# A change to a kernel

A Trainium2 kernel in raw Bass. Each change is traced through the code before it is run; then its result is given, and at the end why.

## The inputs

From the reference program:

~~~python
kernel_name = 'mk_prb_d2_jaxref_r8_d1d3a8'
~~~

The reference program's inputs, by name, type and shape:

~~~text
L0_attn_x: float32 [4, 1024, 128]
L0_attn_WQ: float32 [128, 128]
L0_attn_WK: float32 [128, 128]
L0_attn_WO: float32 [128, 128]
L0_attn_Winv: float32 [128, 128]
L0_attn_U_b: float32 [128, 64]
L0_attn_V_b: float32 [128, 64]
L0_attn_W_b: float32 [128, 64]
L0_attn_bias_b: float32 [128]
L0_attn_U_t: float32 [128, 64]
L0_attn_V_t: float32 [128, 64]
L0_attn_W_t: float32 [128, 64]
L0_attn_X_t: float32 [128, 64]
L0_attn_bias_t: float32 [128]
L0_attn_alpha_bi: float32 []
L0_attn_alpha_tri: float32 []
L0_ffn_W1: float32 [8, 128, 512]
L0_ffn_b1: float32 [8, 512]
L0_ffn_W2: float32 [8, 256, 128]
L0_ffn_b2: float32 [8, 128]
L0_ffn_Wr: float32 [128, 8]
L0_ffn_br: float32 [8]
L1_attn_c_attn_w: float32 [128, 384]
L1_attn_c_attn_b: float32 [384]
L1_attn_c_proj_w: float32 [128, 128]
L1_attn_c_proj_b: float32 [128]
L1_ffn_w_freq_real: float32 [128, 128]
L1_ffn_w_freq_imag: float32 [128, 128]
L1_ffn_bias: float32 [128]
~~~

## The kernel

This version passes the check below. Parts that the changes do not touch are left out, as marked.

~~~python
from contextlib import ExitStack
import numpy as np
import concourse.bass as bass
from concourse import mybir
F32 = mybir.dt.float32
F32R = mybir.dt.float32r
ALU = mybir.AluOpType
ACT = mybir.ActivationFunctionType
AX = mybir.AxisListType
B, T, D, R = 4, 1024, 128, 64
P = 128
NT = B * T // P
TB = T // P
C = 512
NC = B * T // C
E, HF = 8, 256
NH, HD = 16, 8
HG = 4
ST = 4
NS = T // ST
KW = NS + P
MASK = -10000.0
FAR = -1.0e38
EPS = 1e-5
KQ = 3 * HD
KM = KQ + 2
WEIGHTS = ["WQ", "WK", "WO", "Winv"]
THIN = ["U_b", "V_b", "W_b", "U_t", "V_t", "W_t", "X_t"]
class Chain:
    def __init__(self, eng, sem):
        self.eng, self.sem, self.n, self.turn, self.count = eng, sem, 0, None, 0
    def loop(self, turn, count):
        self.turn, self.count, self.at = turn, count, self.n
    def done(self, turns):
        assert self.n - self.at == self.count, (self.n - self.at, self.count)
        self.n, self.turn = self.at + turns * self.count, None
    def __call__(self, ins):
        self.n += 1
        ins.then_inc(self.sem, 1)
        self.eng.wait_ge(self.sem, self.n if self.turn is None else self.turn * self.count + self.n)
MISC = "XVKMYTUF"
MB = (2, 7)
A_AT = 5.1
N_LOADS = 32
PARTS = (2, 0, 1)
def layer1_steps():
    group, cut = 24, 12
    batch = HG * group
    timed = []
    def at(time, kind, b, g, item):
        timed.append((time, len(timed), (kind, b, g, item)))
    for b in range(B):
        for i in range(2):
            at(batch * b - 34 + 3 * i, "X", b, 0, i)
            at(batch * b + 56 + 3 * i, "Y", b, 0, i)
            at(batch * b + 91 + 12 * i, "U", b, 0, i)
            at(batch * b + 93 + 12 * i, "F", b, 0, i)
        for i, tiles in enumerate(((0, 3), (3, 6), (6, 8), (8, 10))):
            at(batch * b - 20 + 3 * i, "V", b, 0, tiles)
        at(batch * b + 1.6, "C", b, 0, 0)
        for g in range(HG):
            now = batch * b + group * g
            for i in range(4):
                at(now - group + i + 0.2, "K", b, g, i)
            for i in range(32):
                at(now - group + A_AT + i * 0.75, "A", b, g, i)
            for half in range(2):
                at(now - group + A_AT + 11.9 + 12 * half, "N", b, g, half)
                at(now - group + A_AT + 13.1 + 12 * half, "M", b, g, half)
                at(now + 14 + 12 * half, "O", b, g, half)
                at(now + 17 + 12 * half, "T", b, g, half)
            for i in range(24):
                at(now + i, "S", b, g, i)
                at(now + i // 4 * 4 + 5.5, "P", b, g, i)
    def between(start, end, b):
        return [(k, sb - b, g, item) for t, _, (k, sb, g, item) in sorted(timed) if start <= t < end]
# ... lines 77 to 80 left out
class Walk:
    def __init__(self):
        self.before, self.per = dict.fromkeys(KINDS, 0), dict.fromkeys(KINDS, 0)
        self.turn = 0
        self.batch = 0
    def no(self, kind, of=1):
        assert self.per[kind] % of == 0 and self.before[kind] % of == 0
        return self.turn * (self.per[kind] // of) + self.before[kind] // of
    def misc(self):
        return sum(self.before[k] for k in MISC) % 2
    def misc_no(self):
        return self.turn * sum(self.per[k] for k in MISC) + sum(self.before[k] for k in MISC)
    def misc_fills(self):
        return self.turn * (sum(self.per[k] for k in MISC) // 2) + sum(self.before[k] for k in MISC) // 2
    def take(self, steps, do):
        for step in steps:
            do(self, *step)
            self.before[step[0]] += 1
    def run(self, eng, do):
        first, turn, last = layer1_steps()
        self.take(first, do)
        start, per = dict(self.before), {k: sum(s[0] == k for s in turn) for k in KINDS}
        assert sum(start[k] for k in MISC) % 2 == 0 and sum(per[k] for k in MISC) % 2 == 0
        with eng.Fori(0, B - 1) as b:
            self.turn, self.batch, self.per = b, b, per
            self.take(turn, do)
        self.turn, self.batch = 0, B - 1
        self.before = {k: start[k] + (B - 1) * per[k] for k in KINDS}
        self.take(last, do)
KINDS = "XVCKANMSPOTUYF"
def build(nc, a, out):
    x_d = a["L0_attn_x"].rearrange("b (t p) d -> p (b t) d", p=P)
    out_d = out.rearrange("b (t p) d -> b p t d", p=P)
    with ExitStack() as ctx:
        def sb(name, shape, dt=F32, scope=ctx):
            return scope.enter_context(nc.sbuf_tensor(name, shape, dt))
        def sem(name):
            return ctx.enter_context(nc.semaphore(name))
        bank = [ctx.enter_context(nc.psum_tensor(f"bank{i}", [P, C], F32)) for i in range(8)]
        x = sb("x_tok", [P, NT, D])
        tokens_a = sb("tokens_a", [P, 2 * B * T])
        weights_a = sb("weights_a", [P, 3 * E * 2 * D])
        routing_a = sb("routing_a", [P, B * T])
        xnT = tokens_a[:, 0:B * T]
        z = tokens_a[:, B * T:2 * B * T]
# ... lines 126 to 128 left out
        MEAN, RSTD = 0, 1
        ident = sb("ident", [P, P])
        identr = sb("identr", [P, P], F32R)
        ones = sb("ones", [P, T])
        al = sb("al", [P, 4])
        bb = sb("bb", [P, 4])
        G = sb("G", [P, D])
        W1 = weights_a[:, 0:E * 2 * HF].rearrange("p (e h) -> p e h", e=E)
        b1 = sb("b1", [P, 2 * HF // P, E])
        W2 = weights_a[:, E * 2 * HF:E * 3 * HF].rearrange("p (e k d) -> p e k d", e=E, k=2)
        b2a = sb("b2a", [E + 1, D])
        Wr = sb("Wr", [P, E])
        brb = sb("brb", [P, E])
        gs = sb("gs", [P, 4, NT])
        desc = sb("desc", [P, E])
        w9 = sb("w9", [P, NT, E + 1])
        w9T = routing_a[0:E + 1, :]
        cw = sb("cw", [P, 3 * D])
        cb = sb("cb", [1, 3 * D])
        wrep = sb("wrep", [P, 2, NH, 32])
        brep = sb("brep", [1, 2, NH, 32])
        bqk = sb("bqk", [P, 2, HG])
        bqk_low = sb("bqk_low", [P, 2, HG])
        lowm = sb("lowm", [P, 2])
        bvb = sb("bvb", [P, D])
        cproj = sb("cproj", [P, D])
        bias2 = sb("bias2", [2, D])
        mask1 = routing_a[:, 0:TB * KW].rearrange("p (t k) -> p t k", t=TB)
        mstr = sb("mstr", [P, C])
        mloc = sb("mloc", [P, P])
        mstr_r = sb("mstr_r", [P, C], F32R)
        mloc_r = sb("mloc_r", [P, P], F32R)
        maskc = sb("maskc", [P, 2])
        NV = (2 + TB) * NH * (HD + 1)
        vaug = tokens_a[:, 0:NV].rearrange("p (j h e) -> p j h e", h=NH, e=HD + 1)
        qz = sb("qz", [P, 2, 4, T], F32R)
        junk = routing_a[:, TB * KW:(TB + 2) * KW].rearrange("p (t k) -> p t k", t=2)
        rd = sb("rd", [P, 2, 16])
        mx = sb("mx", [P, 2, 4, TB])
        nm = sb("nm", [P, 2, 4, 2, TB // 2])
        nmr = sb("nmr", [P, 4, TB // 2], F32R)
        mT = sb("mT", [4 * TB, 2, P], F32R)
        vnext = tokens_a[:, NV:2 * NV].rearrange("p (j h e) -> p j h e", h=NH, e=HD + 1)
        pT = tokens_a[:, 2 * NV:2 * NV + 8 * C].rearrange("p (u q) -> p u q", u=8)
        onum = tokens_a[:, 2 * NV + 8 * C:2 * NV + 10 * C].rearrange("p (u q) -> p u q", u=2)
        on = weights_a[:, 0:TB * D].rearrange("p (t d) -> p t d", t=TB)
        oT = weights_a[:, TB * D:TB * D + T].rearrange("p (u q) -> p u q", u=2)
        yo = weights_a[:, 2 * T:2 * T + 2 * C].rearrange("p (u t d) -> p u t d", u=2, t=4)
        layer0 = ExitStack()
        rcount = sb("rcount", [P, T], scope=layer0)
        w = {n: sb("w_" + n, [P, D], scope=layer0) for n in WEIGHTS}
        vb_t = sb("rq", [P, 3 * R], scope=layer0)
        wb_t = sb("rk", [P, 3 * R], scope=layer0)
        ub2 = sb("ub2", [P, 2 * R], scope=layer0)
        ut = sb("ut", [P, R], scope=layer0)
        LQ = sb("LQ", [P, 3 * R], scope=layer0)
        LK = sb("LK", [P, 4 * R], scope=layer0)
        UB = sb("UB", [P, D], scope=layer0)
        UT = sb("UT", [R, D], scope=layer0)
        woT = sb("woT", [P, D], scope=layer0)
        dft = sb("dft", [P, 3, D], scope=layer0)
        wf = sb("wf", [P, 2, D], scope=layer0)
        aT = sb("aT", [P, 2, D], scope=layer0)
        lg = sb("lg", [P, NT, E], scope=layer0)
        gt = sb("gt", [P, 4, NT, E], scope=layer0)
        w9c = sb("w9c", [E + 1, C], scope=layer0)
        sa = sb("sa", [P, C], scope=layer0)
        sB = sb("sB", [P, C], scope=layer0)
        sc = sb("sc", [R, C], scope=layer0)
        tc = sb("tc", [R, C], scope=layer0)
        tri = sb("tri", [R, C], scope=layer0)
        sil = sb("sil", [P, 2, C], scope=layer0)
        actT = sb("actT", [P, 2, 2, C], scope=layer0)
        yw = sb("yw", [P, 2, 4, D], scope=layer0)
        layer0.close()
        xn2T = sb("xn2T", [P, T])
        kt = sb("kt", [P, 2, C])
        hp = sb("hp", [P, 2, C], F32R)
        qs = sb("qs", [P, T], F32R)
        ks = sb("ks", [P, 2, T], F32R)
        x_in = [sem(f"x_in{b}") for b in range(B)]
        w_in, w1_in = sem("w_in"), sem("w1_in")
        g_const = sem("g_const")
        g_chain, d_chain = sem("g_chain"), sem("d_chain")
        var_ready, sq_ready = sem("var_ready"), sem("sq_ready")
        xn_ready, xT_done, xT_used = sem("xn_ready"), sem("xT_done"), sem("xT_used")
        z_sum, z_ready = sem("z_sum"), sem("z_ready")
        set1, set1_sb, set2, set2_sb = sem("set1"), sem("set1_sb"), sem("set2"), sem("set2_sb")
        identr_ready = sem("identr_ready")
        lg_ps, dif_ready, exp_ready, w9_ready = sem("lg_ps"), sem("dif_ready"), sem("exp_ready"), sem("w9_ready")
        w9_ps, w9T_ready = sem("w9_ps"), sem("w9T_ready")
        r_ps, r_act, r_dve = sem("r_ps"), sem("r_act"), sem("r_dve")
        h_ps, sil_ready, h_used = sem("h_ps"), sem("sil_ready"), sem("h_used")
        y_ps, y_used, yw_used = sem("y_ps"), sem("y_used"), sem("yw_used")
        w9c_ready = sem("w9c_ready")
        m_ps, m_used = sem("m_ps"), [sem("m_used0"), sem("m_used1")]
        kt_ready, hp_ready, qk_ready = sem("kt_ready"), sem("hp_ready"), sem("qk_ready")
        a_ps, a_used = sem("a_ps"), sem("a_used")
        q_rows, qz_clear = sem("q_rows"), sem("qz_clear")
        n_part, n_ready, m_rows = sem("n_part"), sem("n_ready"), sem("m_rows")
        s_ps, p_ready, p_used = sem("s_ps"), sem("p_ready"), sem("p_used")
        v_ready = sem("v_ready")
        on_ready, rd_ready, o_clear = sem("on_ready"), sem("rd_ready"), sem("o_clear")
        apart = sem("apart")
        out_done = [sem(f"out_done{i}") for i in range(2)]
        block = ctx.enter_context(nc.Block())
        def misc_full(eng, w):
            eng.wait_ge(m_ps, w.misc_no() + 1)
        def misc_read(eng, w):
            eng.wait_ge(m_used[w.misc()], w.misc_fills() + 2)
        @block.sync
        def _(sp):
            for b in range(B):
                sp.dma_start(x[:, b * TB:(b + 1) * TB, :], x_d[:, b * TB:(b + 1) * TB, :]).then_inc(x_in[b], 16)
            sp.dma_start(W1[:, :, :], a["L0_ffn_W1"].rearrange("e d h -> d e h")).then_inc(w1_in, 16)
            for k in range(2):
                sp.dma_start(W2[:, :, k, :], a["L0_ffn_W2"][:, k * P:(k + 1) * P, :].rearrange("e p d -> p e d")).then_inc(w1_in, 16)
            sp.dma_start(b1[:, :, :], a["L0_ffn_b1"]).then_inc(w1_in, 16)
            def layer1(w, kind, ahead, g, i):
                if kind == "K" and i == 1:
                    sp.wait_ge(qk_ready, w.no("K") + 3)
                    for r in range(4):
                        rows = slice(32 * r, 32 * r + 32)
                        sp.dma_start(qz[rows, g % 2, r, :].bitcast(F32), qs[rows, :].bitcast(F32)).then_inc(q_rows, 16)
                elif kind == "M":
                    misc_read(sp, w)
                    for r in range(4):
                        for s in range(2):
                            row = (r * 2 + s) * TB // 2
                            sp.dma_start(qz[32 * r + KQ + s:32 * r + KQ + s + 1, g % 2, r, i * C:(i + 1) * C].bitcast(F32),
                                         mT[row:row + TB // 2, i, :].bitcast(F32)).then_inc(m_rows, 16)
                elif kind == "F":
                    misc_read(sp, w)
                    sp.dma_start(out_d[bass.ds(w.batch, 1), :, 4 * i:4 * i + 4, :].rearrange("a p t d -> (a p) t d"),
                                 yo[:, i, :, :]).then_inc(out_done[i], 16)
            sp.wait_ge(qz_clear, 1)
            Walk().run(sp, layer1)
            for k in range(2):
                sp.wait_ge(out_done[k], 16 * (B + 1))
        @block.scalar
        def _(act):
            act.sem_inc(r_act, 2)
            act.sem_inc(xT_used, 2)
            act.sem_inc(out_done[0], 16)
            act.sem_inc(out_done[1], 16)
            act.sem_inc(p_ready, 3)
            act.sem_inc(on_ready, 1)
            act.sem_inc(v_ready, 1)
            loads = [(w[k][:, :], a["L0_attn_" + k]) for k in WEIGHTS]
            loads += [(vb_t[:, 0:R], a["L0_attn_V_b"]), (vb_t[:, 2 * R:3 * R], a["L0_attn_V_t"]),
                      (wb_t[:, 0:R], a["L0_attn_W_b"]), (wb_t[:, 2 * R:3 * R], a["L0_attn_W_t"]),
                      (ub2[:, 0:R], a["L0_attn_U_b"]), (ub2[:, R:2 * R], a["L0_attn_U_b"]),
                      (ut[:, :], a["L0_attn_U_t"]), (LK[:, 3 * R:4 * R], a["L0_attn_X_t"]),
                      (al[:, 0:1], a["L0_attn_alpha_bi"].partition_broadcast(P)),
                      (al[:, 1:2], a["L0_attn_alpha_tri"].partition_broadcast(P)),
                      (bb[:, 0:1], a["L0_attn_bias_b"].rearrange("(p a) -> p a", a=1)),
                      (bb[:, 1:2], a["L0_attn_bias_t"].rearrange("(p a) -> p a", a=1)),
                      (dft[:, :, :], a["dft"]), (wf[:, 0, :], a["L1_ffn_w_freq_real"]),
                      (wf[:, 1, :], a["L1_ffn_w_freq_imag"]), (b2a[1:E + 1, :], a["L0_ffn_b2"]),
                      (Wr[:, :], a["L0_ffn_Wr"]), (brb[:, :], a["L0_ffn_br"].partition_broadcast(P)),
                      (cw[:, :], a["L1_attn_c_attn_w"]),
                      (cb[:, :], a["L1_attn_c_attn_b"].rearrange("(a n) -> a n", a=1)),
                      (bvb[:, :], a["L1_attn_c_attn_b"][2 * D:3 * D].partition_broadcast(P)),
                      (lowm[:, :], a["low_rows"]), (rcount[:, :], a["rcount"].partition_broadcast(P)),
                      (desc[:, :], a["desc"].partition_broadcast(P)), (ident[:, :], a["ident"]),
                      (cproj[:, :], a["L1_attn_c_proj_w"]),
                      (bias2[0:1, :], a["L1_attn_c_proj_b"].rearrange("(a n) -> a n", a=1)),
                      (bias2[1:2, :], a["L1_ffn_bias"].rearrange("(a n) -> a n", a=1))]
            assert len(loads) == N_LOADS
            for dst, src in loads:
                act.dma_start(dst, src).then_inc(w_in, 16)
            def root(n):
                act.wait_ge(var_ready, n)
                nc.scalar.activation(ln[:, 2, :], ln[:, 1, :], ACT.Sqrt).then_inc(sq_ready, 1)
            def xT_out(dst, turn, g):
                act.wait_ge(xT_done, turn * 2 + g + 3)
                nc.scalar.activation(dst, bank[g][:, :], ACT.Copy).then_inc(xT_used, 1)
            root(1)
            with act.Fori(0, NC // 2) as i:
# ... lines 308 to 314 left out
            act.wait_ge(dif_ready, 1)
            nc.scalar.activation(gs[:, 3, :], gs[:, 2, :], ACT.Exp).then_inc(exp_ready, 1)
            for k in range(NC):
                act.wait_ge(w9_ps, k + 1)
# ... lines 319 to 325 left out
                act.wait_ge(r_dve, c * 4 + 2)
                nc.scalar.activation(sc[:, :], bank[6][0:R, :], ACT.Copy).then_inc(r_act, 1)
                for e in range(E):
                    for j in range(2):
                        u = 2 * e + j
                        act.wait_ge(h_ps, c * 2 * E + u + 1)
                        act.wait_ge(h_used, c * 2 * E + u + 1)
                        nc.scalar.activation(sil[:, u % 2, :], bank[2 * (u % 2)][:, :], ACT.Silu,
                                             bias=b1[:, j, e:e + 1]).then_inc(sil_ready, 1)
            root(2)
            def layer1(w, kind, ahead, g, i):
                if kind in "XU":
                    misc_full(act, w)
                    dst = xn2T[:, i * C:(i + 1) * C] if kind == "X" else oT[:, i, :]
                    nc.scalar.activation(dst, bank[MB[w.misc()]][:, :], ACT.Copy).then_inc(m_used[w.misc()], 1)
                elif kind == "K":
                    misc_full(act, w)
                    act.wait_ge(qk_ready, w.no("K") + 1)
                    n, k = w.before["K"] % 2, i // 2
                    nc.scalar.activation(hp[:, n, :], bank[MB[w.misc()]][:, :], ACT.Identity,
                                         bias=bqk_low[:, k, g:g + 1], scale=lowm[:, k:k + 1]).then_inc(hp_ready, 1)
                    nc.scalar.activation(kt[:, n, :], bank[MB[w.misc()]][:, :], ACT.Identity,
                                         bias=bqk[:, k, g:g + 1]).then_inc(m_used[w.misc()], 1)
                elif kind == "M":
                    misc_full(act, w)
                    act.wait_ge(m_rows, w.no("M") * 128 + 128)
                    nc.scalar.activation(mT[:, i, :], bank[MB[w.misc()]][0:4 * TB, 0:P],
                                         ACT.Copy).then_inc(m_used[w.misc()], 1)
                elif kind == "S":
                    u = w.before["S"]
                    act.wait_ge(s_ps, w.no("S") + 1)
                    act.wait_ge(p_used, w.no("S") + 1)
                    later = (PARTS[i % 12 // 4], i // 12) == (1, 0)
                    nc.scalar.activation(pT[:, u % 8, :], bank[3 + u % 3][:, :], ACT.Exp,
                                         bias=maskc[:, 0:1] if later else 0.0).then_inc(p_ready, 1)
                elif kind == "V":
                    values[w.misc()] = w.misc_fills() + 2
                elif kind == "C":
                    for bank_of, fills in values.items():
                        act.wait_ge(m_used[bank_of], fills)
                    act.wait_ge(p_used, w.no("P") + 8)
                    nc.scalar.activation(vaug[:, :, :, :], vnext[:, :, :, :], ACT.Copy).then_inc(v_ready, 1)
                elif kind == "O":
                    act.wait_ge(p_used, w.no("P") + 8)
                    nc.scalar.activation(onum[:, i, :], bank[6][:, :], ACT.Copy).then_inc(on_ready, 1)
            values = {}
            Walk().run(act, layer1)
        @block.gpsimd
        def _(pool):
            pool.sem_inc(yw_used, 2)
            pool.sem_inc(qk_ready, 2)
            pool.sem_inc(m_rows, 128)
            pool.sem_inc(q_rows, 64)
            link = Chain(pool, g_chain)
            nc.gpsimd.memset(ones[:, :], 1.0)
            nc.gpsimd.memset(qz[:, :, :, :].bitcast(F32), 0.0).then_inc(qz_clear, 1)
            nc.gpsimd.memset(maskc[:, :], MASK)
            nc.gpsimd.memset(w9[:, :, 0:1], 1.0)
            nc.gpsimd.memset(mstr[:, :], 0.0)
            link(nc.gpsimd.memset(mloc[:, :], 0.0))
            nc.gpsimd.memset(wrep[:, :, :, :], 0.0)
            nc.gpsimd.memset(brep[:, :, :, :], 0.0)
            nc.gpsimd.affine_select(out=mstr[:, :], in_=mstr[:, :], compare_op=ALU.is_ge, fill=MASK,
                                    base=-(ST - 1), pattern=[[1, C]], channel_multiplier=-ST)
            link(nc.gpsimd.affine_select(out=mloc[:, :], in_=mloc[:, :], compare_op=ALU.is_ge, fill=MASK,
                                         base=0, pattern=[[1, P]], channel_multiplier=-1))
            for lo, other in ((0, 64), (64, 0)):
                last = nc.gpsimd.memset(mloc[lo:lo + 64, other:other + 64], FAR)
            link(last)
            link(nc.gpsimd.memset(brep[:, 1, :, KQ:KM], 1.0))
            pool.sem_inc(g_const, 1)
            pool.wait_ge(w_in, 16 * N_LOADS)
            scale = float(np.float32(1) / np.sqrt(np.float32(HD)))
            for src, dst in ((cw, wrep), (cb, brep)):
                for s in range(3):
                    for k in range(2):
                        last = nc.gpsimd.tensor_scalar(dst[:, k, :, s * HD:(s + 1) * HD],
                                                       src[:, k * D:(k + 1) * D].rearrange("p (h e) -> p h e", h=NH),
                                                       scale if k == 0 else 1.0, None, ALU.mult)
            last.then_inc(g_const, 1)
            for b in range(B):
# ... lines 407 to 410 left out
            with pool.Fori(0, NC) as c:
# ... lines 412 to 414 left out
                for e in range(E):
                    pool.wait_ge(y_used, c * E + e + 3)
                    pool.wait_ge(yw_used, c * E + e + 2)
                    pool.sem_inc(apart, 1)
                    xs = x[:, bass.ds(c * 4, 4), :]
                    nc.gpsimd.tensor_tensor(xs, xs, yw[:, e % 2, :, :], ALU.add).then_inc(yw_used, 1)
            nc.gpsimd.memset(vnext[:, :, :, HD:HD + 1], 1.0)
            link(nc.gpsimd.memset(mask1, 0.0))
            nc.gpsimd.affine_select(out=mask1[:, :, 0:NS], in_=mask1[:, :, 0:NS], compare_op=ALU.is_ge, fill=MASK,
                                    base=-(ST - 1), pattern=[[P, TB], [-ST, NS]], channel_multiplier=1)
            last = nc.gpsimd.affine_select(out=mask1[:, :, NS:KW], in_=mask1[:, :, NS:KW], compare_op=ALU.is_ge, fill=MASK,
                                           base=0, pattern=[[0, TB], [-1, P]], channel_multiplier=1)
            link(last)
            for lo, other in ((0, 64), (64, 0)):
                last = nc.gpsimd.memset(mask1[lo:lo + 64, :, NS + other:NS + other + 64], FAR)
            last.then_inc(g_const, 1)
            def layer1(w, kind, ahead, g, i):
                if kind == "K":
                    k, n = i // 2, w.before["K"] % 2
                    misc_read(pool, w)
                    dst = ks[:, g % 2, :] if k else qs
                    pool.sem_inc(apart, 1)
                    if i == 0:
                        pool.wait_ge(q_rows, w.no("K", 4) * 64 + 64)
                        pool.sem_inc(apart, 1)
                    nc.gpsimd.tensor_tensor(dst[:, (i % 2) * C:(i % 2 + 1) * C], kt[:, n, :],
                                            hp[:, n, :].bitcast(F32), ALU.subtract).then_inc(qk_ready, 1)
            Walk().run(pool, layer1)
        @block.vector
        def _(dve):
            dve.sem_inc(r_dve, 4)
            dve.sem_inc(h_used, 2)
            dve.sem_inc(y_used, 2)
            dve.sem_inc(a_used, 2)
            dve.sem_inc(m_used[0], 1)
            dve.sem_inc(m_used[1], 1)
            link = Chain(dve, d_chain)
            V = nc.vector
            def layer_norm(turn):
                even, odd = stats[:, :, 1], stats[:, :, 4]
                mean, var, sd, s0, s1, rstd = (ln[:, k, :] for k in (0, 1, 2, 3, 4, 5))
                V.tensor_tensor(s0, even, odd, ALU.add)
                V.tensor_tensor(s1, even, odd, ALU.subtract)
                link(V.tensor_tensor(var, stats[:, :, 2], stats[:, :, 5], ALU.add))
                V.tensor_scalar(mean, s0, 0.5, None, ALU.mult)
                V.tensor_scalar(var, var, 1.0 / D, EPS, ALU.mult, ALU.add)
                link(V.tensor_tensor(s1, s1, s1, ALU.mult))
                V.scalar_tensor_tensor(out=var, in0=s1, scalar=0.25, in1=var, op0=ALU.mult, op1=ALU.add).then_inc(var_ready, 1)
                dve.wait_ge(sq_ready, turn)
                link(V.reciprocal(rstd, sd))
                link(V.tensor_tensor(s0, rstd, rstd, ALU.mult))
                link(V.tensor_tensor(s0, s0, var, ALU.mult))
                link(V.tensor_scalar(s0, s0, -0.5, 1.5, ALU.mult, ALU.add))
                link(V.tensor_tensor(rstd, rstd, s0, ALU.mult))
            def normalise(tile, g):
                for t in range(4):
                    last = V.tensor_scalar(xst[:, g, t, :], x[:, tile(4 * g + t), :].rearrange("p a d -> p (a d)"),
                                           ln[:, 0, tile(4 * g + t)], ln[:, 5, tile(4 * g + t)],
                                           ALU.subtract, ALU.mult)
                last.then_inc(xn_ready, 1)
            for b in range(B):
                dve.wait_ge(x_in[b], 16)
                with dve.Fori(0, TB) as t:
                    V.bn_stats(stats[:, bass.ds(t + b * TB, 1), :].rearrange("p a s -> p (a s)"),
                               x[:, bass.ds(t + b * TB, 1), :].rearrange("p a d -> p (a d)"))
            link(V.memset(al[:, 2:3], 1.0))
            layer_norm(1)
# ... lines 482 to 515 left out
            def top(logits, hot, best, tmp):
                link(V.tensor_reduce(best, logits, AX.X, ALU.max))
                link(V.tensor_tensor(hot, logits, best.unsqueeze(2).broadcast_to(wide), ALU.is_equal))
                link(V.tensor_tensor(hot, hot, desc[:, :].unsqueeze(1).broadcast_to(wide), ALU.mult))
                link(V.tensor_reduce(tmp, hot, AX.X, ALU.max))
                link(V.tensor_tensor(hot, hot, tmp.unsqueeze(2).broadcast_to(wide), ALU.is_equal))
            top(lg[:, :, :], gt[:, 0, :, :], gs[:, 0, :], gs[:, 3, :])
            link(V.scalar_tensor_tensor(out=gt[:, 1, :, :], in0=gt[:, 0, :, :], scalar=-3.0e38, in1=lg[:, :, :],
                                        op0=ALU.mult, op1=ALU.add))
            top(gt[:, 1, :, :], gt[:, 2, :, :], gs[:, 1, :], gs[:, 3, :])
# ... lines 526 to 533 left out
            with dve.Fori(0, NC) as c:
                xs = x[:, bass.ds(c * 4, 4), :]
                def weigh(e):
                    dve.wait_ge(y_ps, c * E + e + 1)
                    dve.wait_ge(yw_used, c * E + e + 1)
                    V.tensor_tensor(yw[:, e % 2, :, :], bank[4 + e % 2][:, :].rearrange("p (t d) -> p t d", t=4),
                                    w9[:, bass.ds(c * 4, 4), e + 1:e + 2].broadcast_to([P, 4, D]),
                                    ALU.mult).then_inc(y_used, 1)
# ... lines 542 to 549 left out
                for e in range(E):
# ... lines 551 to 556 left out
                    if e == 0:
                        dve.wait_ge(r_ps, c * 5 + 5)
                        V.tensor_tensor(xs, xs, bank[7][:, :].rearrange("p (t d) -> p t d", t=4),
                                        ALU.add).then_inc(r_dve, 1)
                    else:
                        weigh(e - 1)
                weigh(E - 1)
            dve.wait_ge(yw_used, NC * E + 2)
            with dve.Fori(0, NT) as t:
                V.bn_stats(stats[:, bass.ds(t, 1), :].rearrange("p a s -> p (a s)"),
                           x[:, bass.ds(t, 1), :].rearrange("p a d -> p (a d)"))
            link(V.memset(al[:, 3:4], 1.0))
            layer_norm(2)
            dve.wait_ge(g_const, 3)
            V.memset(bank[6][:, :], 0.0).then_inc(o_clear, 1)
            y_done = {}
            def layer1(w, kind, ahead, g, i):
                if kind == "X":
                    normalise(lambda t: bass.ds((w.batch + ahead) * TB + t, 1), i)
                    return
                if kind in "VTYF":
                    misc_full(dve, w)
                if kind in MISC:
                    misc, used = bank[MB[w.misc()]], m_used[w.misc()]
                if kind == "V":
                    lo, hi = i
                    if lo == 0:
                        dve.wait_ge(v_ready, w.no("C") + 1)
                        dve.sem_inc(apart, 1)
                    V.tensor_tensor(vnext[:, lo:hi, :, 0:HD],
                                    misc[:, 0:(hi - lo) * D].rearrange("p (j h e) -> p j h e", h=NH, e=HD),
                                    bvb[:, :].rearrange("p (h e) -> p h e", h=NH).unsqueeze(1)
                                    .broadcast_to([P, hi - lo, NH, HD]), ALU.add).then_inc(used, 1)
                elif kind == "A":
                    u = w.before["A"]
                    t, r = divmod(i, 4)
                    dve.wait_ge(a_ps, w.no("A") + 1)
                    dve.sem_inc(apart, 1)
                    V.tensor_tensor_reduce(junk[:, u % 2, :], bank[u % 2][:, 0:KW], mask1[:, t, :], 1.0, -3.0e38,
                                           ALU.add, ALU.max, mx[:, g % 2, r, t:t + 1]).then_inc(a_used, 1)
                elif kind == "N":
                    top4 = mx[:, g % 2, :, 4 * i:4 * i + 4]
                    dve.wait_ge(a_used, w.no("A") + 2)
                    V.tensor_scalar(nmr[:, :, :], top4, -1.0, None, ALU.mult).then_inc(n_part, 1)
                    dve.wait_ge(n_part, w.no("N") + 1)
                    V.tensor_copy(nm[:, i, :, 0, :], nmr[:, :, :].bitcast(F32))
                    V.scalar_tensor_tensor(out=nm[:, i, :, 1, :], in0=top4, scalar=-1.0,
                                           in1=nmr[:, :, :].bitcast(F32), op0=ALU.mult,
                                           op1=ALU.subtract).then_inc(n_ready, 1)
                elif kind == "T":
                    sums = misc[:, :].rearrange("p (t r e) -> p t r e", t=4, r=4)
                    inv = rd[:, i, :].rearrange("p (t r e) -> p t r e", t=4, e=1)
                    V.reciprocal(inv, sums[:, :, :, HD:HD + 1]).then_inc(rd_ready, 1)
                    dve.wait_ge(rd_ready, w.no("T") + 1)
                    V.tensor_tensor(on[:, 4 * i:4 * i + 4, g * 32:(g + 1) * 32].rearrange("p t (r e) -> p t r e", r=4),
                                    sums[:, :, :, 0:HD], inv.broadcast_to([P, 4, 4, HD]), ALU.mult).then_inc(used, 1)
                elif kind == "Y":
                    xs = x[:, bass.ds(w.batch * TB + 4 * i, 4), :]
                    V.tensor_tensor(xs, xs, misc[:, :].rearrange("p (t d) -> p t d", t=4), ALU.add).then_inc(used, 1)
                    y_done[i] = (used, w.misc_fills() + 2)
                elif kind == "F":
                    dve.wait_ge(*y_done[i])
                    dve.wait_ge(out_done[i], w.batch * 16 + 16)
                    V.tensor_tensor(yo[:, i, :, :], x[:, bass.ds(w.batch * TB + 4 * i, 4), :],
                                    misc[:, :].rearrange("p (t d) -> p t d", t=4), ALU.add).then_inc(used, 1)
            Walk().run(dve, layer1)
        @block.tensor
        def _(pe):
            pe.sem_inc(xT_done, 2)
            pe.sem_inc(p_used, 8)
            def transposes(turn, g):
                pe.wait_ge(xn_ready, turn * 2 + g + 1)
                pe.wait_ge(xT_used, turn * 2 + g + 1)
                for t in range(4):
                    last = pe.transpose(bank[g][:, t * P:(t + 1) * P], xst[:, g, t, :], ident[:, :])
                last.then_inc(xT_done, 1)
            def mm(o, l, r_, first=True, last=True, **k):
                return pe.matmul(o, l, r_, start=first, stop=last, **k)
# ... lines 635 to 675 left out
            with pe.Fori(0, NC) as c:
                xc, zc = xnT[:, bass.ds(c * C, C)], z[:, bass.ds(c * C, C)]
                def hidden(e):
                    for j in range(2):
                        u = 2 * e + j
                        pe.wait_ge(h_used, c * 2 * E + u + 1)
                        for half in range(2):
                            last = mm(bank[2 * (u % 2) + half][:, :], W1[:, e, half * HF + j * P:half * HF + (j + 1) * P], xc)
                        last.then_inc(h_ps, 1)
                def down(e):
                    pe.wait_ge(h_used, c * 2 * E + 2 * e + 4)
                    pe.wait_ge(y_used, c * E + e + 1)
                    for t in range(4):
                        for j in range(2):
                            last = mm(bank[4 + e % 2][:, t * P:(t + 1) * P], actT[:, e % 2, j, t * P:(t + 1) * P],
                                      W2[:, e, j, :], j == 0, j == 1)
                    last.then_inc(y_ps, 1)
# ... lines 693 to 696 left out
                pe.wait_ge(r_act, c * 2 + 3)
                pe.sem_inc(apart, 1)
                mm(bank[6][0:R, :], LQ[:, 2 * R:3 * R], xc).then_inc(r_ps, 1)
                pe.wait_ge(r_dve, c * 4 + 5)
# ... lines 701 to 712 left out
                    down(e - 1)
                down(E - 1)
            pe.wait_ge(identr_ready, 3)
            pe.wait_ge(h_used, NC * 2 * E + 2)
            pe.wait_ge(r_dve, NC * 4 + 4)
            pe.wait_ge(y_used, NC * E + 2)
            pe.wait_ge(o_clear, 1)
            pending = []
            def layer1(w, kind, ahead, g, i):
                tiles = [slice(k * P, (k + 1) * P) for k in range(4)]
                if kind in MISC:
                    pe.wait_ge(m_used[w.misc()], w.misc_fills() + 1)
                    o = bank[MB[w.misc()]]
                if kind in "VKF":
                    for bank_of, fills in pending:
                        if bank_of != w.misc():
                            pe.wait_ge(m_used[bank_of], fills)
                    pending.clear()
                if kind == "X":
                    pe.wait_ge(xn_ready, w.no("X") + NC + 1)
                    for k in range(4):
                        last = pe.transpose(o[:, tiles[k]], xst[:, i, k, :], ident[:, :])
                    last.then_inc(m_ps, 1)
                    pending.append((w.misc(), w.misc_fills() + 2))
                elif kind == "V":
                    for k, j in enumerate(range(*i)):
                        rows = xn2T[:, ST - 1 + C * j:C * (j + 1):ST] if j < 2 else xn2T[:, (j - 2) * P:(j - 1) * P]
                        last = mm(o[:, tiles[k]], rows, cw[:, 2 * D:3 * D])
                    last.then_inc(m_ps, 1)
                elif kind == "K":
                    mm(o[:, :], wrep[:, i // 2, 4 * g:4 * g + 4, :].rearrange("p h e -> p (h e)"),
                       xn2T[:, (i % 2) * C:(i % 2 + 1) * C]).then_inc(m_ps, 1)
                elif kind == "A":
                    u = w.before["A"]
                    t, r = divmod(i, 4)
                    if i == 0:
                        pe.wait_ge(qk_ready, w.no("K") + 2)
                        pe.wait_ge(q_rows, w.no("K", 4) * 64 + 64)
                    pe.wait_ge(a_used, w.no("A") + 1)
                    q = qz[:, g % 2, r, t * P:(t + 1) * P]
                    mm(bank[u % 2][:, 0:NS], q, ks[:, g % 2, ST - 1:T:ST])
                    mm(bank[u % 2][:, NS:KW], q, ks[:, g % 2, t * P:(t + 1) * P]).then_inc(a_ps, 1)
                elif kind == "M":
                    pe.wait_ge(n_ready, w.no("N"))
                    pe.sem_inc(apart, 1)
                    pe.transpose(o[0:4 * TB, 0:P], nm[:, i, :, :, :].rearrange("p r s t -> p (r s t)"),
                                 ident[:, :]).then_inc(m_ps, 1)
                elif kind == "S":
                    u = w.before["S"]
                    qc, r, part = i // 12, i % 4, PARTS[i % 12 // 4]
                    if i % 12 == 0:
                        pe.wait_ge(m_rows, w.no("M") * 128 + 128)
                    pe.wait_ge(p_ready, w.no("S") + 1)
                    o = bank[3 + u % 3]
                    q = qz[:, g % 2, r, qc * C:(qc + 1) * C]
                    if part < 2:
                        keys = ks[:, g % 2, ST - 1 + C * part:C * (part + 1):ST]
                        last = mm(o[:, :], keys, q, True, part != qc)
                        if part == qc:
                            last = mm(o[:, :], identr[:, :], mstr_r[:, :], False, True)
                    else:
                        for j, s in enumerate(tiles):
                            mm(o[:, s], ks[:, g % 2, qc * C + j * P:qc * C + (j + 1) * P], q[:, s],
                               j == 0, False, skip_group_check=True)
                        last = mm(o[:, :].rearrange("p (t k) -> p t k", t=4), identr[:, :],
                                  mloc_r[:, :].unsqueeze(1).broadcast_to([P, 4, P]), False, True,
                                  skip_group_check=True)
                    last.then_inc(s_ps, 1)
                elif kind == "P":
                    u = w.before["P"]
                    qc, r, part = i // 12, i % 4, PARTS[i % 12 // 4]
                    pe.wait_ge(p_ready, w.no("P") + 4)
                    if (g, i) == (0, 0):
                        pe.wait_ge(v_ready, w.no("C") + 1)
                    if i % 12 == 0:
                        pe.wait_ge(on_ready, w.no("O") + 1)
                    o = bank[6][32 * r:32 * r + HD + 1, :]
                    if part < 2:
                        last = mm(o, vaug[:, part, 4 * g + r, :], pT[:, u % 8, :], False, part == 1,
                                  skip_group_check=True)
                    else:
                        for j, s in enumerate(tiles):
                            last = mm(o[:, s], vaug[:, 2 + 4 * qc + j, 4 * g + r, :], pT[:, u % 8, s],
                                      j == 0, False, skip_group_check=True)
                    last.then_inc(p_used, 1)
                elif kind == "T":
                    pe.wait_ge(on_ready, w.no("O") + 1)
                    for s in tiles:
                        last = pe.transpose(o[:, s], onum[:, i, s], ident[:, :])
                    last.then_inc(m_ps, 1)
                    attended[i] = (w.misc(), w.misc_fills() + 2)
                elif kind == "U":
                    bank_of, fills = attended[i]
                    if bank_of != w.misc():
                        pe.wait_ge(m_used[bank_of], fills)
                    for k, s in enumerate(tiles):
                        last = pe.transpose(o[:, s], on[:, 4 * i + k, :], ident[:, :])
                    last.then_inc(m_ps, 1)
                    pending.append((w.misc(), w.misc_fills() + 2))
                elif kind == "Y":
                    for k, s in enumerate(tiles):
                        mm(o[:, s], xn2T[:, i * C + k * P:i * C + (k + 1) * P], G[:, :], True, False)
                        last = mm(o[:, s], ones[0:2, 0:P], bias2[:, :], False, True)
                    last.then_inc(m_ps, 1)
                elif kind == "F":
# ... lines 818 to 823 left out
INS = """L0_attn_x L0_attn_WQ L0_attn_WK L0_attn_WO L0_attn_Winv L0_attn_U_b L0_attn_V_b L0_attn_W_b L0_attn_bias_b
# ... lines 825 to 827 left out
def constants():
    k = np.arange(D)
    angle = 2.0 * np.pi * ((k[:, None] * k[None, :]) % D) / D
    low = np.zeros((P, 2))
    low[:, 0] = k % 32 // HD == 2
    low[:, 1] = k % 32 // HD == 1
    made = {"dft": np.stack([np.cos(angle), np.sin(angle), -np.sin(angle)], 1), "low_rows": low,
            "rcount": 1.0 / np.arange(1, T + 1), "desc": np.arange(E, 0, -1), "ident": np.eye(P)}
    return {n: np.ascontiguousarray(v, np.float32) for n, v in made.items()}
def kernel(**inputs):
# ... lines 838 to 848 left out
    for name, v in arrays.items():
        args[name[:-5]] = nc.dram_tensor(name, v.shape, mybir.dt.from_np(v.dtype), kind="ExternalInput").ap()
    out = nc.dram_tensor("out_dram", (B, T, D), F32, kind="ExternalOutput").ap()
# ... lines 852 to 855 left out
~~~

## The check

Each version is built for the chip and then run in the instruction-level simulator with its race detector on. The run must end, and the outputs must be finite and agree with the reference within bounds. A version can fail by a data race, a semaphore race, a deadlock, NaN or inf, wrong values, a read of memory that it has not written, or a refusal by the build. The simulator fills memory that was never written with NaN and refuses most reads of bytes that still belong to an earlier tile.

## Change 1, to the kernel above

~~~diff
--- before.py
+++ after.py
@@ -40,6 +40,8 @@
         self.eng.wait_ge(self.sem, self.n if self.turn is None else self.turn * self.count + self.n)
 MISC = "XVKMYTUF"
 MB = (2, 7)
+AB = (0, 1, 5)
+SB = (3, 4)
 A_AT = 5.1
 N_LOADS = 32
 PARTS = (2, 0, 1)
@@ -162,7 +164,6 @@
         NV = (2 + TB) * NH * (HD + 1)
         vaug = tokens_a[:, 0:NV].rearrange("p (j h e) -> p j h e", h=NH, e=HD + 1)
         qz = sb("qz", [P, 2, 4, T], F32R)
-        junk = routing_a[:, TB * KW:(TB + 2) * KW].rearrange("p (t k) -> p t k", t=2)
         rd = sb("rd", [P, 2, 16])
         mx = sb("mx", [P, 2, 4, TB])
         nm = sb("nm", [P, 2, 4, 2, TB // 2])
@@ -203,6 +204,7 @@
         layer0.close()
         xn2T = sb("xn2T", [P, T])
         kt = sb("kt", [P, 2, C])
+        junk = sb("junk", [P, len(AB), KW])
         hp = sb("hp", [P, 2, C], F32R)
         qs = sb("qs", [P, T], F32R)
         ks = sb("ks", [P, 2, T], F32R)
@@ -271,7 +273,7 @@
             act.sem_inc(xT_used, 2)
             act.sem_inc(out_done[0], 16)
             act.sem_inc(out_done[1], 16)
-            act.sem_inc(p_ready, 3)
+            act.sem_inc(p_ready, len(SB))
             act.sem_inc(on_ready, 1)
             act.sem_inc(v_ready, 1)
             loads = [(w[k][:, :], a["L0_attn_" + k]) for k in WEIGHTS]
@@ -356,7 +358,7 @@
                     act.wait_ge(s_ps, w.no("S") + 1)
                     act.wait_ge(p_used, w.no("S") + 1)
                     later = (PARTS[i % 12 // 4], i // 12) == (1, 0)
-                    nc.scalar.activation(pT[:, u % 8, :], bank[3 + u % 3][:, :], ACT.Exp,
+                    nc.scalar.activation(pT[:, u % 8, :], bank[SB[u % len(SB)]][:, :], ACT.Exp,
                                          bias=maskc[:, 0:1] if later else 0.0).then_inc(p_ready, 1)
                 elif kind == "V":
                     values[w.misc()] = w.misc_fills() + 2
@@ -445,7 +447,7 @@
             dve.sem_inc(r_dve, 4)
             dve.sem_inc(h_used, 2)
             dve.sem_inc(y_used, 2)
-            dve.sem_inc(a_used, 2)
+            dve.sem_inc(a_used, len(AB))
             dve.sem_inc(m_used[0], 1)
             dve.sem_inc(m_used[1], 1)
             link = Chain(dve, d_chain)
@@ -588,15 +590,14 @@
                                     bvb[:, :].rearrange("p (h e) -> p h e", h=NH).unsqueeze(1)
                                     .broadcast_to([P, hi - lo, NH, HD]), ALU.add).then_inc(used, 1)
                 elif kind == "A":
-                    u = w.before["A"]
                     t, r = divmod(i, 4)
                     dve.wait_ge(a_ps, w.no("A") + 1)
                     dve.sem_inc(apart, 1)
-                    V.tensor_tensor_reduce(junk[:, u % 2, :], bank[u % 2][:, 0:KW], mask1[:, t, :], 1.0, -3.0e38,
+                    V.tensor_tensor_reduce(junk[:, i % len(AB), :], bank[AB[i % len(AB)]][:, 0:KW], mask1[:, t, :], 1.0, -3.0e38,
                                            ALU.add, ALU.max, mx[:, g % 2, r, t:t + 1]).then_inc(a_used, 1)
                 elif kind == "N":
                     top4 = mx[:, g % 2, :, 4 * i:4 * i + 4]
-                    dve.wait_ge(a_used, w.no("A") + 2)
+                    dve.wait_ge(a_used, w.no("A") + len(AB))
                     V.tensor_scalar(nmr[:, :, :], top4, -1.0, None, ALU.mult).then_inc(n_part, 1)
                     dve.wait_ge(n_part, w.no("N") + 1)
                     V.tensor_copy(nm[:, i, :, 0, :], nmr[:, :, :].bitcast(F32))
@@ -743,15 +744,14 @@
                     mm(o[:, :], wrep[:, i // 2, 4 * g:4 * g + 4, :].rearrange("p h e -> p (h e)"),
                        xn2T[:, (i % 2) * C:(i % 2 + 1) * C]).then_inc(m_ps, 1)
                 elif kind == "A":
-                    u = w.before["A"]
                     t, r = divmod(i, 4)
                     if i == 0:
                         pe.wait_ge(qk_ready, w.no("K") + 2)
                         pe.wait_ge(q_rows, w.no("K", 4) * 64 + 64)
-                    pe.wait_ge(a_used, w.no("A") + 1)
+                    pe.wait_ge(a_used, w.no("A") + (1 if i >= 32 % len(AB) else 1 + len(AB) - 32 % len(AB)))
                     q = qz[:, g % 2, r, t * P:(t + 1) * P]
-                    mm(bank[u % 2][:, 0:NS], q, ks[:, g % 2, ST - 1:T:ST])
-                    mm(bank[u % 2][:, NS:KW], q, ks[:, g % 2, t * P:(t + 1) * P]).then_inc(a_ps, 1)
+                    mm(bank[AB[i % len(AB)]][:, 0:NS], q, ks[:, g % 2, ST - 1:T:ST])
+                    mm(bank[AB[i % len(AB)]][:, NS:KW], q, ks[:, g % 2, t * P:(t + 1) * P]).then_inc(a_ps, 1)
                 elif kind == "M":
                     pe.wait_ge(n_ready, w.no("N"))
                     pe.sem_inc(apart, 1)
@@ -763,7 +763,7 @@
                     if i % 12 == 0:
                         pe.wait_ge(m_rows, w.no("M") * 128 + 128)
                     pe.wait_ge(p_ready, w.no("S") + 1)
-                    o = bank[3 + u % 3]
+                    o = bank[SB[u % len(SB)]]
                     q = qz[:, g % 2, r, qc * C:(qc + 1) * C]
                     if part < 2:
                         keys = ks[:, g % 2, ST - 1 + C * part:C * (part + 1):ST]
@@ -781,7 +781,7 @@
                 elif kind == "P":
                     u = w.before["P"]
                     qc, r, part = i // 12, i % 4, PARTS[i % 12 // 4]
-                    pe.wait_ge(p_ready, w.no("P") + 4)
+                    pe.wait_ge(p_ready, w.no("P") + 1 + len(SB))
                     if (g, i) == (0, 0):
                         pe.wait_ge(v_ready, w.no("C") + 1)
                     if i % 12 == 0:
~~~

### Trace

1. Hunks in order.
 - Constants `AB = (0, 1, 5)` and `SB = (3, 4)`.
 - `junk` leaves `routing_a` and becomes its own tensor [P, 3, 384], allocated after `layer0.close()` between `kt` and `hp`.
 - The initial `p_ready` goes from 3 to 2.
 - ACT step S reads `bank[SB[u % 2]]`.
 - The initial `a_used` goes from 2 to 3.
 - DVE step A uses `junk` slot i % 3 and bank AB[i % 3]. Step N waits `no("A") + 3`.
 - PE step A has a new threshold and bank. PE step S has a new bank. PE step P waits `no("P") + 3`.

2. Does the A rotation survive the group boundary, since 32 is not a multiple of 3? Let n be the global A number. After read m completes, `a_used` is 3 + m + 1.
 - For i ≥ 3 the bank's previous user is n-3, which needs n+1. The code waits n+1.
 - i=0 (bank 0): the previous user is i=30 of the last group, n-2, which needs n+2. 32 % 3 = 2, so i < 2 waits n + 1 + 3 - 2 = n+2.
 - i=1 (bank 1): the previous user is i=31, also n-2, and n+2 is waited.
 - i=2 (bank 5): the previous user is i=29, n-5, which needs n-1. The code waits n+1.
 - First trips: n=0 waits 2 and n=1 waits 3, both met by the initial 3. n=2 waits 3. n=3 waits 4, the first read.
 - Last group, i=31: n+1 covers i=28, the same bank 1.
 Inside the Fori, i is a static item number and `w.no` adds turn × per, so the arithmetic holds on each turn.

3. Do `AB` choices on the two engines agree? Both use i % 3 of the same step. DVE waits `a_ps >= no("A") + 1`, matmul n complete. The A times of one group run from 5.1 to 28.35 and the next group starts at 29.1, so groups do not interleave and i order is n order.

4. N: `dve.wait_ge(a_used, w.no("A") + len(AB))` asks for 3 + the number of A steps already walked. Half 0 at 17.0 comes after A 15 (16.35) and before A 16 (17.1). Half 1 at 29.0 comes after A 31. Those reads are earlier on DVE, so `mx` is complete and no later increment is needed.

5. The S rotation: a batch has 4 × 24 = 96 S steps, even, so u % 2 from `before` keeps its phase across turns. S n overwrites the bank of n-2, whose exp leaves `p_ready` at 2 + (n-2) + 1 = n+1, the value PE waits. S 0 waits 1 and S 1 waits 2 against the initial 2. P n needs exp n: 2 + n + 1 = n+3, equal to `w.no("P") + 1 + len(SB)`. The ACT read and PE write both use SB[u % 2] with the same count.

6. Can the shorter S rotation deadlock with P? At time 4k+5.5 PE issues P 4k..4k+3, with S issued up to 4k+5. S 4k+5 waits for exp 4k+3, which waits for `p_used` of P 4k-5. That P was issued at 4k-2.5. Every wait points to an earlier step of the common order or to earlier work in the same step, and each engine walks that order. For A the dependence is n-3 or n-2, also earlier. No cycle appears.

7. Bank 5 in its new role: layer 0 writes it in `down` (`bank[4 + e % 2]`) and DVE reads it in `weigh`. PE waits `y_used >= NC * E + 2` before layer 1, all 64 reads done. Banks 0 and 1 follow `h_used` and `r_dve` waits. In layer 1, MISC has 2 and 7, S has 3 and 4, O and P have 6. Bank 5 has only the A step as user. A bank × quadrant collision would need two engines in one of these banks at once; steps 2 and 5 exclude that.

8. `junk` slots: are writes to one slot ordered? DVE A n waits `a_ps` n+1, and that matmul's `a_used` wait covered the slot's previous write (n-3, n-2 for i = 0 and 1, or n-5 for i = 2). The previous write is therefore complete. Nobody reads `junk`. The size 384 fp32 per slot matches `bank[..][:, 0:KW]` and `mask1[:, t, :]`. The operands are one PSUM and one SBUF input, legal for DVE.

9. Space: the layer0 scope sums to 49152 bytes per partition. The tensors after the close took 24576 and now take 24576 + 4608 = 29184, still under the scope's high mark, so the peak does not grow.

10. The shift changes what each tensor overlays, if the freed space is reused from its start. In offsets: `junk` 8192-12800 over `ut`, `LQ`, `LK`, `UB`, `UT`, `woT`, part of `dft`; `hp` 12800-16896 over `dft`, `wf`, `aT`, `lg`, the start of `gt`; `qs` 16896-20992 over `gt` and `w9c`; `ks` 20992-29184 over `w9c`, `sa`, `sB`, `sc` and the start of `tc`. Is a layer 0 reader still active?
 - `junk`: `LQ` is read by PE in the MoE loop. DVE writes after `a_ps`, from a later PE matmul, and the Trainium skill's tensor engine page says matmuls complete in program order.
 - `hp`: ACT writes after `m_ps`, behind PE's X transposes, which waited `xn_ready`. DVE raises it after the whole of layer 0 and the linked `layer_norm(2)`, so its `lg` and `gt` uses are over.
 - `ks` and `qs`: Pool writes after `m_used` from ACT's `kt` copy, behind the same chain. `sc` is written by ACT, and PE waits `r_dve >= NC * 4 + 4` before layer 1. `sil`, `actT` and `yw` lie beyond 29184.
 - Load DMAs: Pool waits `w_in` for all 32, and DVE waits `g_const` 3, raised afterwards.
 Some layer 0 users are in left-out lines, but the printed joins cover all engines: DVE also waits `yw_used` for Pool's final adds.

11. Did another reuse lean on the old n-2 coupling of A? `nm[:, i]` is rewritten 24 time units after M reads it. DVE has by then waited `a_ps` of A steps that follow that transpose on PE. `ks` and `qz` reuse passes through K matmuls, later on PE than the old A and S reads. `mx` is read and written by DVE, with `n_part` and later `a_ps` joins between. None uses the A depth.

12. Names: the removed `u` has no remaining use in either A branch, while S keeps its own. The old `junk` area in `routing_a` lay beyond `mask1` (3072 floats), so `mask1` is untouched.

13. Weighing: the riskiest new access is PE's A write at i=0 or 1 of a new group, where the rotation phase breaks. The n+2 threshold closes it. The next is the moved `hp`/`qs`/`ks` overlay, closed by `xn_ready`, `m_ps`, `m_used`. No fault is found; the forecast is a pass.

Verdict before the run: it passes the check (chance of passing: 92 in 100).

### Result

The version passed the check.

## Why change 1 passed

A near version failed with a data race:

~~~text
RaceCondition: Single-core race (core 0)
WRITE(routing_a) without proper synchronization with prior op WRITE(routing_a) which is DVE instruction #396, but this WRITE is only synchronized with DVE instructions through #394.
Prior Instruction I-2576 : DVE TENSOR_TENSOR_REDUCE_ADD_MAX out=[dt.float32@routing_a_set+3072:[[4096, 128], [1, 384]], dt.float32@mx_set:[[64, 128], [1, 1]]] in=[dt.float32@bank0_set:[[512, 128], [1, 384]], dt.float32@routing_a_set:[[4096, 128], [1, 384]], -300000000000000000000000000000000000000, 1] isa_opcode=174 verify=True op_name=TENSOR_TENSOR_REDUCE_ADD_MAX rd1_en=True subdim=0 shape=CustomDveShape.TTSS imm2=0.0 row=1 perf_max=0 stateful=False 
[cut]
~~~

From that version to this one:

~~~diff
--- before.py
+++ after.py
@@ -165,5 +165,4 @@
         vaug = tokens_a[:, 0:NV].rearrange("p (j h e) -> p j h e", h=NH, e=HD + 1)
         qz = sb("qz", [P, 2, 4, T], F32R)
-        junk = routing_a[:, TB * KW:(TB + 2) * KW].rearrange("p (t k) -> p t k", t=2)
         rd = sb("rd", [P, 2, 16])
         mx = sb("mx", [P, 2, 4, TB])
@@ -206,4 +205,5 @@
         xn2T = sb("xn2T", [P, T])
         kt = sb("kt", [P, 2, C])
+        junk = sb("junk", [P, len(AB), KW])
         hp = sb("hp", [P, 2, C], F32R)
         qs = sb("qs", [P, T], F32R)
@@ -591,9 +591,8 @@
                                     .broadcast_to([P, hi - lo, NH, HD]), ALU.add).then_inc(used, 1)
                 elif kind == "A":
-                    u = w.before["A"]
                     t, r = divmod(i, 4)
                     dve.wait_ge(a_ps, w.no("A") + 1)
                     dve.sem_inc(apart, 1)
-                    V.tensor_tensor_reduce(junk[:, u % 2, :], bank[AB[i % len(AB)]][:, 0:KW], mask1[:, t, :], 1.0, -3.0e38,
+                    V.tensor_tensor_reduce(junk[:, i % len(AB), :], bank[AB[i % len(AB)]][:, 0:KW], mask1[:, t, :], 1.0, -3.0e38,
                                            ALU.add, ALU.max, mx[:, g % 2, r, t:t + 1]).then_inc(a_used, 1)
                 elif kind == "N":
~~~

The change could most easily have broken at the scratch writes of step A. With three banks, PE's A matmul n (i ≥ 3) waits only `a_used` n+1, so it knows that read n-3 is done, not n-2. The DVE write to `junk` waits on that matmul's `a_ps`.

The code's rule is that a scratch slot may return no sooner than the wait reaches. `junk[:, i % len(AB), :]` gives slot and bank the same index. The slot's previous writer is therefore the bank's previous reader: n-3, or n-2 for i = 0 and 1, where the threshold is n+2. For i = 2 it is n-5.

The near version already had `AB` banks but kept `junk[:, u % 2, :]`, whose previous writer is n-2. Its message names a prior WRITE at `routing_a_set+3072`, the start of the old `junk`, made while reading bank0. The later WRITE was synchronised only through #394, with #396 outstanding. The later instruction is cut; likely it is the A step two later, such as n = 2 after n = 0, where the wait of 3 is met by the initial credit.

In the first kernel two banks and two slots matched, and n+1 covered n-2. The move to an own tensor makes room for three slots: its 4608 bytes stay within the 49152 of the closed layer 0 scope.

On a chip. No chip run of this version is shown, and a pass in the simulator leaves that open.

The trace in hindsight. The forecast was right. Step 8 decided it: it asked whether two writes to one `junk` slot are ordered, and tied the slot to the matmul's `a_used` wait. Step 2 supplied the thresholds, including n+2 for i = 0 and 1. Step 13 ranked the bank's boundary phase first rather than the slot, which is the risk that the near run exposed; both are closed.

One number is false: step 11 puts the rewrite of `nm[:, i]` 24 time units after M reads it. N recurs every 24, but M comes 1.2 after N, so the gap is 22.8; the order that the step relies on is unchanged. Steps 7 and 10 rest partly on left-out layer 0 lines, and step 10 also on the assumption that freed space is reused from its start. The pass settles, for the simulator, their doubts about bank 5 and the shifted `hp`, `qs` and `ks`, and the deadlock question of step 6.

To carry over. When a PSUM rotation is deepened and its waits are loosened to match, check that in every scratch buffer written by the same step and ordered by those waits alone a slot returns no sooner than the wait reaches, here by rotating with the same index and depth, including where the item count is not a multiple of the depth.
